# Sandwich-normalised decay attention and gated FFN layer on split fp16 operands

A Trainium2 kernel in raw Bass, and a series of changes to it. Each change is traced through the code, then its result is given.

The kernel works on units of 256 tokens: slot `s` runs attention for unit `s` and the gated FFN for unit `s - 1`, first in a lone slot 0, then in a loop body of four slots per sequence, then in four unrolled slots. Sync loads tokens into the two halves of `x_t`, restacks the heads and stores `y2`; TensorE multiplies into eight PSUM banks; ScalarE and VectorE evacuate the banks and share with GpSimd the high and low fp16 halves, masks, state updates and layer norms. Vector's `start` also splits and scales the QKV weights, and slot 0 rounds the FFN weights to fp8 values held in fp16. Every engine has its own instruction stream, and named semaphores with counts that grow over the whole run order the reads and writes that cross engines. The state is carried between chunks of 128 tokens and cleared at the end of each sequence.

## The inputs

The reference program's inputs, by name, type and shape:

~~~text
L0_attn_x: float32 [4, 1024, 512]
L0_attn_w_qkv: float32 [1536, 512]
L0_attn_b_qkv: float32 [1536]
L0_attn_w_out: float32 [512, 512]
L0_attn_b_out: float32 [512]
L0_ffn_gate_w: float32 [512, 1536]
L0_ffn_up_w: float32 [512, 1536]
L0_ffn_down_w: float32 [1536, 512]
L0_ffn_gate_scale: float32 [1536]
L0_ffn_up_scale: float32 [1536]
L0_ffn_down_scale: float32 [512]
~~~

## The kernel

This version passes the check below.

~~~python
from contextlib import ExitStack
import numpy as np
import concourse.bass as bass
from concourse import mybir
F32 = mybir.dt.float32
F16 = mybir.dt.float16
U32 = mybir.dt.uint32
ALU = mybir.AluOpType
ACT = mybir.ActivationFunctionType
AX = mybir.AxisListType
RMAX = bass.bass_isa.ReduceOp.max
P = 128
D = 512
KT = D // P
I = 1536
IT = I // P
H = 16
DH = D // H
HG = P // DH
TOK = 256
T = TOK // P
EPS = 1e-5
P_SHIFT = 20
EXPONENT = 0x7F800000
E4M3_TINY = 2.0 ** -6
E4M3_MAGIC = 1.5 * 2.0 ** 20
E4M3_NAN = float(np.float32(3.4028235e38 / 464.0))
def sandwich(nc, x, w_qkv_t, b_qk, b_v, w_out_t, b_out, gate_w, up_w, down_w, gate_s, up_s, down_s,
             mask_c, decay_q_c, decay_k_c, lam_c, eye_c, out):
    units = x.shape[0] // TOK
    per_seq = 1024 // TOK
    x_u = x.rearrange("(n t p) d -> n p t d", t=T, p=P)
    out_u = out.rearrange("(n t p) d -> n t p d", t=T, p=P)
    with ExitStack() as ctx:
        def sb(name, shape, dt=F32):
            return ctx.enter_context(nc.sbuf_tensor(name, shape, dt))
        def sem(name):
            return ctx.enter_context(nc.semaphore(name))
        wqkv_hi = sb("wqkv_hi", [P, KT, 3 * D], F16)
        wqkv_lo = sb("wqkv_lo", [P, KT, 3 * D], F16)
        wout = sb("wout", [P, KT, D])
        gate_q = sb("gate_q", [P, KT, I], F16)
        up_q = sb("up_q", [P, KT, I], F16)
        down_q = sb("down_q", [P, IT, D], F16)
        mask = sb("mask", [P, H, P])
        decay_q = sb("decay_q", [P, D])
        decay_k = sb("decay_k", [P, D])
        lam = sb("lam", [P, KT, P])
        eye = sb("eye", [P, P])
        bqk = sb("bqk", [P, 2 * KT])
        bv = sb("bv", [P, D])
        bo = sb("bo", [P, D])
        ds_t = sb("ds_t", [P, D])
        gs_t = sb("gs_t", [P, IT])
        us_t = sb("us_t", [P, IT])
        small = sb("small", [P, 48])
        eps_t = sb("eps_t", [P, 2, T])
        x_t = sb("x_t", [P, 2, T, D])
        nrm = sb("nrm", [P, T, D])
        x_hl = sb("x_hl", [P, 2, KT, TOK], F16)
        qk = sb("qk", [P, 2 * KT, TOK])
        v32 = sb("v32", [P, T, D])
        v_hl = sb("v_hl", [P, 2, T, D], F16)
        kd = sb("kd", [P, T, D])
        p32 = sb("p32", [P, 2, D])
        o32 = sb("o32", [P, T, D])
        o_t = sb("o_t", [P, T, KT, P])
        y32 = sb("y32", [P, T, D])
        state = sb("state", [P, KT, P])
        state_d = sb("state_d", [P, KT, P])
        x1 = sb("x1", [P, 2, T, D])
        stats = sb("stats", [P, 4, T, 6])
        mv = sb("mv", [P, 4, T, 2])
        rstd = sb("rstd", [P, 4, 2, T])
        att_pool = sb("att_pool", [P, KT * 3 * D])
        stacks = att_pool[:, 0:2 * H * TOK // 2].bitcast(F16).rearrange(
            "p (s h t) -> p s h t", s=2, h=H)
        split = att_pool[:, 2 * H * TOK // 2:KT * 3 * D].bitcast(F16)
        qk_hl = split.rearrange("p (s k t) -> p s k t", s=2, k=2 * KT)
        pr_hl = split.rearrange("p (s h c) -> p s h c", s=2, h=H)
        w_stage = att_pool[:, :].rearrange("p (k n) -> p k n", k=KT)
        ffn_pool = sb("ffn_pool", [P, 6656])
        h_hl = ffn_pool[:, 0:3072].bitcast(F16).rearrange("p (s k t) -> p s k t", s=2, k=IT)
        sil = ffn_pool[:, 3072:3584].rearrange("p (j t) -> p j t", j=2)
        y2 = ffn_pool[:, 3584:4608].rearrange("p (t d) -> p t d", t=T)
        h32 = ffn_pool[:, 4608:5632].rearrange("p (i n) -> p i n", i=2)
        x1_hl = ffn_pool[:, 5632:6656].bitcast(F16).rearrange("p (s k t) -> p s k t", s=2, k=KT)
        f_stage = [ffn_pool[:, 0:1536], ffn_pool[:, 1536:3072]]
        f_magic = [ffn_pool[:, 3072:4608], ffn_pool[:, 4608:6144]]
        bank = [ctx.enter_context(nc.psum_tensor(f"bank{n}", [P, D], F32)) for n in range(8)]
        b_gate, b_up, b_y, b_att = bank[0], bank[1], bank[2], bank[7]
        b_t = [bank[3], bank[4]]
        b_s = [bank[5], bank[6]]
        w_in = [sem(f"w_in{k}") for k in range(KT)]
        bias_in, tab_in, scl_in, wout_in = sem("bias_in"), sem("tab_in"), sem("scl_in"), sem("wout_in")
        f_in = [sem("f_in0"), sem("f_in1")]
        chain = sem("chain")
        w_max, w_max_all = sem("w_max"), sem("w_max_all")
        w_hi_d, w_lo_d = sem("w_hi_d"), sem("w_lo_d")
        f_magic_d, f_sum_d, f_q_d = sem("f_magic_d"), sem("f_sum_d"), sem("f_q_d")
        f_max, f_max_all, f_scale_d = sem("f_max"), sem("f_max_all"), sem("f_scale_d")
        bn_seen = sem("bn_seen")
        state_0, eps_d = sem("state_0"), sem("eps_d")
        x_in = [sem("x_in0"), sem("x_in1")]
        y2_free = sem("y2_free")
        q_stacked, k_stacked, stored = sem("q_stacked"), sem("k_stacked"), sem("stored")
        x_tr, qk_mm, v_mm, x1_tr, k_tr = sem("x_tr"), sem("qk_mm"), sem("v_mm"), sem("x1_tr"), sem("k_tr")
        score_mm, carry_mm, state_mm, att_mm = sem("score_mm"), sem("carry_mm"), sem("state_mm"), sem("att_mm")
        o_tr, out_mm, gate_mm, up_mm, down_mm = sem("o_tr"), sem("out_mm"), sem("gate_mm"), sem("up_mm"), sem("down_mm")
        x_hi_d, qk_d, qk_hi_d, v_hi_d, x1_hi_d = sem("x_hi_d"), sem("qk_d"), sem("qk_hi_d"), sem("v_hi_d"), sem("x1_hi_d")
        p_hi_d, o_t_d, silu_d, h_hi_d = sem("p_hi_d"), sem("o_t_d"), sem("silu_d"), sem("h_hi_d")
        x_lo_d, v_d, kd_d, x1_lo_d = sem("x_lo_d"), sem("v_d"), sem("kd_d"), sem("x1_lo_d")
        p_d, carry_d, state_u, o_d, h_d, y_d, y2_d = (sem("p_d"), sem("carry_d"), sem("state_u"), sem("o_d"),
                                                      sem("h_d"), sem("y_d"), sem("y2_d"))
        bn_d = [sem(f"bn_d{n}") for n in range(4)]
        mv_d = [sem(f"mv_d{n}") for n in range(4)]
        nrm_d = [sem(f"nrm_d{n}") for n in range(4)]
        qk_lo_d, v_lo_d, p_lo_d, h_lo_d = sem("qk_lo_d"), sem("v_lo_d"), sem("p_lo_d"), sem("h_lo_d")
        state_dec, x1_d, fin_d = sem("state_dec"), sem("x1_d"), sem("fin_d")
        ve_d = [sem(f"ve_d{n}") for n in range(4)]
        rs_d = [sem(f"rs_d{n}") for n in range(4)]
        N_BIAS, N_TAB, N_SCL = 2, 5, 3
        LN_X, LN_Y, LN_X1, LN_Y2 = range(4)
        last = units - 1
        def piece_in(n):
            w, k = (gate_w, up_w, down_w)[n // 4], n % 4
            if n < 8:
                return w[k * P:(k + 1) * P, :]
            return w[3 * k * P:3 * (k + 1) * P, :].rearrange("(c p) n -> p c n", p=P)
        def stage_for(n):
            return f_stage[n % 2] if n < 8 else f_stage[n % 2].rearrange("p (c n) -> p c n", n=D)
        def piece_out(n):
            if n < 8:
                return (gate_q, up_q)[n // 4][:, n % 4]
            return down_q[:, 3 * (n % 4):3 * (n % 4) + 3].rearrange("p c n -> p (c n)")
        def slots(fori, slot, start, end):
            start()
            slot(0, 0, att=True, ffn=False, nxt=True)
            with fori(0, (units - per_seq) // per_seq) as seq:
                for j in range(1, per_seq + 1):
                    slot(seq * per_seq + j, j % per_seq, att=True, ffn=True, nxt=True)
            for s in range(units - per_seq + 1, units + 1):
                slot(s, s % per_seq, att=s < units, ffn=True, nxt=s < last)
            end()
        block = ctx.enter_context(nc.Block())
        @block.sync
        def _(sp):
            def start():
                sp.sem_inc(y2_free, 1)
                sp.dma_start(x_t[:, 0], x_u[0]).then_inc(x_in[0], 16)
                for k in range(KT):
                    sp.dma_start(w_stage[:, k], w_qkv_t[k * P:(k + 1) * P, :]).then_inc(w_in[k], 16)
                sp.dma_start(bv[:, :], b_v).then_inc(bias_in, 16)
                for dst, src in ((mask[:, :, :], mask_c), (decay_q[:, :], decay_q_c),
                                 (decay_k[:, :], decay_k_c), (lam[:, :, :], lam_c)):
                    sp.dma_start(dst, src).then_inc(tab_in, 16)
                sp.dma_start(wout[:, :, :], w_out_t.rearrange("(k p) n -> p k n", p=P)).then_inc(wout_in, 16)
                sp.dma_start(bo[:, :], b_out).then_inc(wout_in, 16)
            def slot(s, m, att, ffn, nxt):
                if nxt:
                    if not (type(s) is int and s == 0):
                        sp.wait_ge(x1_d, 2 * s)
                    sp.dma_start(x_t[:, (m + 1) % 2], x_u[s + 1]).then_inc(x_in[(m + 1) % 2], 16)
                if att:
                    for which, done, parts in ((0, q_stacked, (0, 1, 0, 1)), (1, k_stacked, (0, 0, 1, 1))):
                        sp.wait_ge(qk_hi_d, 4 * s + 2 + 2 * which)
                        sp.wait_ge(qk_lo_d, 4 * s + 2 + 2 * which)
                        for j in range(HG):
                            for r in range(4):
                                sp.dma_start(stacks[DH * r:DH * (r + 1), which, j::HG, :],
                                             qk_hl[DH * j:DH * (j + 1), parts[r], KT * which:KT * (which + 1), :]
                                             ).then_inc(done, 16)
                if not ffn:
                    for n in range(2, 12):
                        sp.wait_ge(f_q_d, n - 1)
                        sp.dma_start(stage_for(n), piece_in(n)).then_inc(f_in[n % 2], 16)
                if ffn:
                    for t in range(T):
                        sp.wait_ge(fin_d, 2 * (s - 1) + t + 1)
                        sp.dma_start(out_u[s - 1, t], y2[:, t]).then_inc(stored, 16)
                    sp.wait_ge(stored, 16 * T * s)
                    sp.sem_inc(y2_free, 1)
            slots(sp.Fori, slot, start, lambda: None)
        @block.scalar
        def _(act):
            def start():
                act.dma_start(eye[:, :], eye_c).then_inc(tab_in, 16)
                act.dma_start(bqk[:, :], b_qk).then_inc(bias_in, 16)
                act.dma_start(gs_t[:, :], gate_s).then_inc(scl_in, 16)
                act.dma_start(us_t[:, :], up_s).then_inc(scl_in, 16)
                act.dma_start(ds_t[:, :], down_s).then_inc(scl_in, 16)
                for n in range(2):
                    act.dma_start(stage_for(n), piece_in(n)).then_inc(f_in[n], 16)
                split_x(0)
            def split_x(n):
                for j in range(2):
                    act.wait_ge(x_tr, 2 * n + j + 1)
                    nc.scalar.copy(x_hl[:, 0, 2 * j:2 * j + 2].rearrange("p k t -> p (k t)"),
                                   b_s[j][:, :]).then_inc(x_hi_d, 1)
            def probs_hi(s, c):
                if c:
                    act.wait_ge(att_mm, 2 * s + 1)
                for g in range(KT):
                    act.wait_ge(p_d, 8 * s + 4 * c + g + 1)
                    nc.scalar.copy(pr_hl[:, 0, 4 * g:4 * g + 4].rearrange("p h c -> p (h c)"),
                                   p32[:, g % 2]).then_inc(p_hi_d, 1)
            def silu(v, i):
                act.wait_ge(gate_mm, 6 * v + i + 1)
                if i:
                    act.wait_ge(h_d, 6 * v + i)
                for j in range(2):
                    ins = nc.scalar.activation(sil[:, j], b_gate[:, j * TOK:(j + 1) * TOK], ACT.Silu,
                                               scale=gs_t[:, 2 * i + j:2 * i + j + 1])
                ins.then_inc(silu_d, 1)
            def h_hi(v, i):
                act.wait_ge(h_d, 6 * v + i + 1)
                nc.scalar.copy(h_hl[:, 0, 2 * i:2 * i + 2].rearrange("p k t -> p (k t)"),
                               h32[:, i % 2]).then_inc(h_hi_d, 1)
            def out_t(s, c):
                act.wait_ge(o_tr, 2 * s + c + 1)
                nc.scalar.copy(o_t[:, c].rearrange("p k c -> p (k c)"), b_t[c][:, :]).then_inc(o_t_d, 1)
            def slot(s, m, att, ffn, nxt):
                v = s - 1
                if att:
                    for i in range(4):
                        act.wait_ge(qk_mm, 4 * s + i + 1)
                        for j in range(2):
                            o = 2 * i + j
                            ins = nc.scalar.activation(qk[:, o], b_t[i % 2][:, j * TOK:(j + 1) * TOK],
                                                       ACT.Identity, bias=bqk[:, o:o + 1])
                        ins.then_inc(qk_d, 1)
                        act.wait_ge(qk_d, 4 * s + i + 1)
                        nc.scalar.copy(qk_hl[:, 0, 2 * i:2 * i + 2].rearrange("p k t -> p (k t)"),
                                       qk[:, 2 * i:2 * i + 2].rearrange("p k t -> p (k t)")
                                       ).then_inc(qk_hi_d, 1)
                if ffn:
                    for j in range(2):
                        act.wait_ge(x1_tr, 2 * v + j + 1)
                        nc.scalar.copy(x1_hl[:, 0, 2 * j:2 * j + 2].rearrange("p k t -> p (k t)"),
                                       b_s[j][:, :]).then_inc(x1_hi_d, 1)
                if att:
                    for t in range(T):
                        act.wait_ge(v_d, 2 * s + t + 1)
                        nc.scalar.copy(v_hl[:, 0, t], v32[:, t]).then_inc(v_hi_d, 1)
                if ffn:
                    if type(s) is int and s == 1:
                        act.wait_ge(f_scale_d, 1)
                    silu(v, 0)
                if att:
                    probs_hi(s, 0)
                if ffn:
                    silu(v, 1)
                    h_hi(v, 0)
                    silu(v, 2)
                    h_hi(v, 1)
                if att:
                    probs_hi(s, 1)
                if ffn:
                    silu(v, 3)
                    h_hi(v, 2)
                if nxt:
                    split_x(s + 1)
                if ffn:
                    silu(v, 4)
                    h_hi(v, 3)
                if att:
                    out_t(s, 0)
                if ffn:
                    silu(v, 5)
                    h_hi(v, 4)
                    h_hi(v, 5)
                if att:
                    out_t(s, 1)
            slots(act.Fori, slot, start, lambda: None)
        @block.tensor
        def _(pe):
            def transpose_x(n):
                pe.wait_ge(nrm_d[LN_X], 2 * n + 2)
                for j in range(2):
                    for kk in range(2):
                        for t in range(T):
                            ins = nc.tensor.transpose(b_s[j][:, kk * TOK + t * P:kk * TOK + (t + 1) * P],
                                                      nrm[:, t, (2 * j + kk) * P:(2 * j + kk + 1) * P], eye[:, :])
                    ins.then_inc(x_tr, 1)
            def start():
                pe.wait_ge(tab_in, 16 * N_TAB)
                transpose_x(0)
                pe.wait_ge(state_0, 1)
            def gate_up(v, i):
                if i == 0:
                    pe.wait_ge(x1_lo_d, 2 * v + 2)
                else:
                    pe.wait_ge(silu_d, 6 * v + i)
                for w, b, done in ((gate_q, b_gate, gate_mm), (up_q, b_up, up_mm)):
                    if done is up_mm and i:
                        pe.wait_ge(h_d, 6 * v + i)
                    for j in range(2):
                        o = 2 * i + j
                        for k in range(KT):
                            for part in range(2):
                                ins = nc.tensor.matmul(b[:, j * TOK:(j + 1) * TOK], w[:, k, o * P:(o + 1) * P],
                                                       x1_hl[:, part, k], start=(k == 0 and part == 0),
                                                       stop=(k == KT - 1 and part == 1))
                    ins.then_inc(done, 1)
            def down(v, t):
                pe.wait_ge(h_hi_d, 6 * v + 6)
                pe.wait_ge(h_lo_d, 6 * v + 6)
                for k in range(IT):
                    for part in range(2):
                        ins = nc.tensor.matmul((b_gate, b_up)[t][:, :], h_hl[:, part, k, t * P:(t + 1) * P],
                                               down_q[:, k], start=(k == 0 and part == 0),
                                               stop=(k == IT - 1 and part == 1))
                ins.then_inc(down_mm, 1)
            def scores(s, c):
                if c == 0:
                    pe.wait_ge(q_stacked, 256 * s + 256)
                    pe.wait_ge(k_stacked, 256 * s + 256)
                for g in range(KT):
                    if c or g >= 2:
                        pe.wait_ge(p_d, 8 * s + 4 * c + g - 1)
                    for j in range(HG):
                        h = HG * g + j
                        ins = nc.tensor.matmul(b_s[g % 2][:, j * P:(j + 1) * P],
                                               stacks[:, 1, h, c * P:(c + 1) * P],
                                               stacks[:, 0, h, c * P:(c + 1) * P], start=True, stop=True)
                    ins.then_inc(score_mm, 1)
            def carry_and_state(s, c):
                if c == 0:
                    pe.wait_ge(kd_d, 2 * s + 2)
                else:
                    pe.wait_ge(carry_d, 2 * s + 1)
                if not (c == 0 and type(s) is int and s == 0):
                    pe.wait_ge(state_u, 2 * s + c)
                for g in range(KT):
                    ins = nc.tensor.matmul(b_t[0][:, g * P:(g + 1) * P], qk[:, g, c * P:(c + 1) * P],
                                           state[:, g], start=True, stop=True)
                ins.then_inc(carry_mm, 1)
                for g in range(KT):
                    ins = nc.tensor.matmul(b_t[1][:, g * P:(g + 1) * P], kd[:, c, g * P:(g + 1) * P],
                                           v32[:, c, g * P:(g + 1) * P], start=True, stop=True)
                ins.then_inc(state_mm, 1)
            def attend(s, c):
                pe.wait_ge(p_hi_d, 8 * s + 4 * c + 4)
                pe.wait_ge(p_lo_d, 8 * s + 4 * c + 4)
                pe.wait_ge(v_hi_d, 2 * s + c + 1)
                pe.wait_ge(v_lo_d, 2 * s + c + 1)
                if c:
                    pe.wait_ge(o_d, 2 * s + 1)
                elif not (type(s) is int and s == 0):
                    pe.wait_ge(y_d, 2 * s)
                for h in range(H):
                    for n, (a, b) in enumerate(((0, 0), (0, 1), (1, 0))):
                        ins = nc.tensor.matmul(b_att[:, h * DH:(h + 1) * DH], pr_hl[:, a, h],
                                               v_hl[:, b, c, h * DH:(h + 1) * DH], start=(n == 0), stop=(n == 2))
                ins.then_inc(att_mm, 1)
            def transpose_o(s, c):
                pe.wait_ge(o_d, 2 * s + c + 1)
                if c == 0:
                    pe.wait_ge(carry_d, 2 * s + 2)
                else:
                    pe.wait_ge(state_u, 2 * s + 2)
                for k in range(KT):
                    ins = nc.tensor.transpose(b_t[c][:, k * P:(k + 1) * P], o32[:, c, k * P:(k + 1) * P], eye[:, :])
                ins.then_inc(o_tr, 1)
            def project(s, c):
                pe.wait_ge(o_t_d, 2 * s + c + 1)
                if c:
                    pe.wait_ge(o_d, 2 * s + 2)
                elif not (type(s) is int and s == 0):
                    pe.wait_ge(y_d, 2 * s)
                for k in range(KT):
                    ins = nc.tensor.matmul((b_y, b_att)[c][:, :], o_t[:, c, k], wout[:, k], start=(k == 0),
                                           stop=(k == KT - 1))
                ins.then_inc(out_mm, 1)
            def slot(s, m, att, ffn, nxt):
                v = s - 1
                first = type(s) is int and s == 0
                if att:
                    pe.wait_ge(x_lo_d, 2 * s + 2)
                    for i in range(4):
                        if i >= 2:
                            pe.wait_ge(qk_d, 4 * s + i - 1)
                        elif not first:
                            pe.wait_ge(o_t_d, 2 * s - 1 + i)
                        for j in range(2):
                            o = 2 * i + j
                            for k in range(KT):
                                if first and i == 0 and j == 0:
                                    pe.wait_ge(w_hi_d, k + 1)
                                    pe.wait_ge(w_lo_d, k + 1)
                                for n, (a, b) in enumerate(((0, 0), (0, 1), (1, 0))):
                                    ins = nc.tensor.matmul(b_t[i % 2][:, j * TOK:(j + 1) * TOK],
                                                           (wqkv_hi, wqkv_lo)[a][:, k, o * P:(o + 1) * P],
                                                           x_hl[:, b, k], start=(k == 0 and n == 0),
                                                           stop=(k == KT - 1 and n == 2))
                        ins.then_inc(qk_mm, 1)
                if ffn:
                    pe.wait_ge(nrm_d[LN_X1], 2 * v + 2)
                    for j in range(2):
                        if not att:
                            pe.wait_ge(p_d, 8 * v + 7 + j)
                        for kk in range(2):
                            for t in range(T):
                                ins = nc.tensor.transpose(b_s[j][:, kk * TOK + t * P:kk * TOK + (t + 1) * P],
                                                          nrm[:, t, (2 * j + kk) * P:(2 * j + kk + 1) * P], eye[:, :])
                        ins.then_inc(x1_tr, 1)
                if att:
                    for t in range(T):
                        pe.wait_ge(qk_d, 4 * s + 3 + t)
                        for k in range(KT):
                            for n, (a, b) in enumerate(((0, 0), (0, 1), (1, 0))):
                                ins = nc.tensor.matmul(b_t[t][:, :], x_hl[:, b, k, t * P:(t + 1) * P],
                                                       (wqkv_hi, wqkv_lo)[a][:, k, 2 * D:3 * D],
                                                       start=(k == 0 and n == 0), stop=(k == KT - 1 and n == 2))
                        ins.then_inc(v_mm, 1)
                    for c in range(T):
                        pe.wait_ge(v_d, 2 * s + c + 1)
                        for g in range(KT):
                            ins = nc.tensor.transpose(b_t[c][:, g * P:(g + 1) * P],
                                                      qk[:, KT + g, c * P:(c + 1) * P], eye[:, :])
                        ins.then_inc(k_tr, 1)
                if ffn:
                    gate_up(v, 0)
                if att:
                    if ffn:
                        pe.wait_ge(x1_lo_d, 2 * v + 2)
                    scores(s, 0)
                if ffn:
                    gate_up(v, 1)
                if att:
                    carry_and_state(s, 0)
                if ffn:
                    gate_up(v, 2)
                if att:
                    attend(s, 0)
                    scores(s, 1)
                if ffn:
                    gate_up(v, 3)
                if att:
                    carry_and_state(s, 1)
                if nxt:
                    pe.wait_ge(p_d, 8 * s + 8)
                    transpose_x(s + 1)
                if ffn:
                    gate_up(v, 4)
                if att:
                    transpose_o(s, 0)
                    attend(s, 1)
                if ffn:
                    gate_up(v, 5)
                for t in range(T):
                    if att:
                        if t:
                            transpose_o(s, 1)
                        elif first:
                            pe.wait_ge(wout_in, 32)
                        project(s, t)
                    if ffn:
                        down(v, t)
            slots(pe.Fori, slot, start, lambda: None)
        @block.gpsimd
        def _(pool):
            def inverse_std(ln, val, cols):
                nc.gpsimd.tensor_tensor(rstd[:, ln, 0, cols], mv[:, ln, cols, 1], eps_t[:, 0, cols],
                                        ALU.add).then_inc(ve_d[ln], 1)
                pool.wait_ge(ve_d[ln], val)
                nc.gpsimd.tensor_tensor(rstd[:, ln, 1, cols], rstd[:, ln, 0, cols], eps_t[:, 1, cols],
                                        ALU.pow).then_inc(rs_d[ln], 1)
            def inverse_std_x(n):
                pool.wait_ge(mv_d[LN_X], 2 * n + 2)
                inverse_std(LN_X, n + 1, slice(0, T))
            def start():
                nc.gpsimd.memset(eps_t[:, 0, :], EPS).then_inc(eps_d, 1)
                nc.gpsimd.memset(eps_t[:, 1, :], -0.5).then_inc(eps_d, 1)
                nc.gpsimd.memset(state[:, :, :], 0.0).then_inc(state_0, 1)
                pool.wait_ge(eps_d, 2)
                inverse_std_x(0)
                pool.wait_ge(w_max, 1)
                nc.gpsimd.partition_all_reduce(small[:, 6:7], small[:, 5:6], P, RMAX).then_inc(w_max_all, 1)
                pool.wait_ge(state_0, 1)
            def quant_sum(n):
                pool.wait_ge(f_magic_d, n + 1)
                nc.gpsimd.tensor_tensor(f_stage[n % 2], f_stage[n % 2], f_magic[n % 2], ALU.add
                                        ).then_inc(f_sum_d, 1)
            def h_lo(v, i):
                pool.wait_ge(h_hi_d, 6 * v + i + 1)
                nc.gpsimd.tensor_tensor(h_hl[:, 1, 2 * i:2 * i + 2].rearrange("p k t -> p (k t)"), h32[:, i % 2],
                                        h_hl[:, 0, 2 * i:2 * i + 2].rearrange("p k t -> p (k t)"),
                                        ALU.subtract).then_inc(h_lo_d, 1)
            def state_decay(s, c):
                if not (c == 0 and type(s) is int and s == 0):
                    pool.wait_ge(state_u, 2 * s + c)
                nc.gpsimd.tensor_tensor(state_d[:, :, :], state[:, :, :], lam[:, :, :], ALU.mult
                                        ).then_inc(state_dec, 1)
            def probs_lo(s, c):
                for g in range(KT):
                    pool.wait_ge(p_hi_d, 8 * s + 4 * c + g + 1)
                    nc.gpsimd.tensor_tensor(pr_hl[:, 1, 4 * g:4 * g + 4].rearrange("p h c -> p (h c)"), p32[:, g % 2],
                                            pr_hl[:, 0, 4 * g:4 * g + 4].rearrange("p h c -> p (h c)"),
                                            ALU.subtract).then_inc(p_lo_d, 1)
            def slot(s, m, att, ffn, nxt):
                v = s - 1
                first = type(s) is int and s == 0
                if att:
                    for i in range(4):
                        pool.wait_ge(qk_hi_d, 4 * s + i + 1)
                        nc.gpsimd.tensor_tensor(qk_hl[:, 1, 2 * i:2 * i + 2].rearrange("p k t -> p (k t)"),
                                                qk[:, 2 * i:2 * i + 2].rearrange("p k t -> p (k t)"),
                                                qk_hl[:, 0, 2 * i:2 * i + 2].rearrange("p k t -> p (k t)"),
                                                ALU.subtract).then_inc(qk_lo_d, 1)
                    for t in range(T):
                        pool.wait_ge(v_hi_d, 2 * s + t + 1)
                        nc.gpsimd.tensor_tensor(v_hl[:, 1, t], v32[:, t], v_hl[:, 0, t], ALU.subtract
                                                ).then_inc(v_lo_d, 1)
                    if first:
                        pool.wait_ge(tab_in, 16 * N_TAB)
                    state_decay(s, 0)
                if nxt:
                    inverse_std_x(s + 1)
                if not ffn:
                    for n in range(4):
                        quant_sum(n)
                if att:
                    probs_lo(s, 0)
                if ffn:
                    h_lo(v, 0)
                    h_lo(v, 1)
                if not ffn:
                    for n in range(4, 8):
                        quant_sum(n)
                if att:
                    state_decay(s, 1)
                    probs_lo(s, 1)
                if ffn:
                    for i in range(2, 6):
                        h_lo(v, i)
                if not ffn:
                    for n in range(8, 12):
                        quant_sum(n)
                for t in range(T):
                    if att:
                        pool.wait_ge(mv_d[LN_Y], 2 * s + t + 1)
                        inverse_std(LN_Y, 2 * s + t + 1, slice(t, t + 1))
                        pool.wait_ge(nrm_d[LN_Y], 2 * s + t + 1)
                        nc.gpsimd.tensor_tensor(x1[:, m % 2, t], x_t[:, m % 2, t], y32[:, t], ALU.add
                                                ).then_inc(x1_d, 1)
                        pool.wait_ge(mv_d[LN_X1], 2 * s + t + 1)
                        inverse_std(LN_X1, 2 * s + t + 1, slice(t, t + 1))
                    if ffn:
                        pool.wait_ge(mv_d[LN_Y2], 2 * v + t + 1)
                        inverse_std(LN_Y2, 2 * v + t + 1, slice(t, t + 1))
                        pool.wait_ge(nrm_d[LN_Y2], 2 * v + t + 1)
                        nc.gpsimd.tensor_tensor(y2[:, t], x1[:, (m + 1) % 2, t], y2[:, t], ALU.add
                                                ).then_inc(fin_d, 1)
                if not ffn:
                    pool.wait_ge(f_max, 1)
                    nc.gpsimd.partition_all_reduce(small[:, 24:28], small[:, 20:24], P, RMAX).then_inc(f_max_all, 1)
            slots(pool.Fori, slot, start, lambda: None)
        @block.vector
        def _(dve):
            links = [0]
            def link(ins):
                links[0] += 1
                ins.then_inc(chain, 1)
                dve.wait_ge(chain, links[0])
            def col(a, n=1):
                return small[:, a:a + n]
            def power_of_two(dst, src, low, high):
                link(nc.vector.tensor_scalar(dst.bitcast(U32), src.bitcast(U32), EXPONENT, None, ALU.bitwise_and))
                link(nc.vector.tensor_scalar(dst, dst, low, high, ALU.max, ALU.min))
            def prepare_qkv():
                for k in range(KT):
                    dve.wait_ge(w_in[k], 16)
                    nc.vector.tensor_reduce(col(k), w_stage[:, k], AX.X, ALU.max, apply_absolute_value=True)
                dve.wait_ge(bias_in, 16 * N_BIAS)
                nc.vector.tensor_reduce(col(7), bqk[:, :], AX.X, ALU.max, apply_absolute_value=True)
                link(nc.vector.tensor_reduce(col(8), bv[:, :], AX.X, ALU.max, apply_absolute_value=True))
                link(nc.vector.tensor_tensor(col(7), col(7), col(8), ALU.max))
                link(nc.vector.tensor_scalar(col(4), col(7), 1.0 / 256.0, None, ALU.mult))
                nc.vector.tensor_reduce(col(5), col(0, 5), AX.X, ALU.max).then_inc(w_max, 1)
                dve.wait_ge(w_max_all, 1)
                power_of_two(col(9), col(6), 2.0 ** -30, 2.0 ** 35)
                link(nc.vector.tensor_scalar(col(10), col(9), 2.0 ** -5, None, ALU.mult))
                link(nc.vector.reciprocal(col(11), col(10)))
                for k in range(KT):
                    nc.vector.tensor_scalar(wqkv_hi[:, k], w_stage[:, k], col(11), None, ALU.mult).then_inc(w_hi_d, 1)
                    dve.wait_ge(w_hi_d, k + 1)
                    nc.vector.scalar_tensor_tensor(out=wqkv_lo[:, k], in0=w_stage[:, k], scalar=col(11),
                                                   in1=wqkv_hi[:, k], op0=ALU.mult, op1=ALU.subtract
                                                   ).then_inc(w_lo_d, 1)
                nc.vector.tensor_scalar(bqk[:, :], bqk[:, :], col(11), None, ALU.mult)
                nc.vector.tensor_scalar(bv[:, :], bv[:, :], col(11), None, ALU.mult)
                link(nc.vector.tensor_tensor(col(12), col(10), col(10), ALU.mult))
                link(nc.vector.scalar_tensor_tensor(out=col(13), in0=col(12), scalar=2.0 ** P_SHIFT, in1=col(10),
                                                    op0=ALU.mult, op1=ALU.mult))
            def quant(n):
                w, magic, q = f_stage[n % 2], f_magic[n % 2], piece_out(n)
                dve.wait_ge(f_in[n % 2], 16 * (n // 2 + 1))
                link(nc.vector.tensor_scalar(magic.bitcast(U32), w.bitcast(U32), EXPONENT, None, ALU.bitwise_and))
                nc.vector.tensor_scalar(magic, magic, E4M3_TINY, E4M3_MAGIC, ALU.max, ALU.mult
                                        ).then_inc(f_magic_d, 1)
                if n:
                    quant_end(n - 1)
            def quant_end(n):
                w, magic, q = f_stage[n % 2], f_magic[n % 2], piece_out(n)
                dve.wait_ge(f_sum_d, n + 1)
                link(nc.vector.tensor_tensor(q, w, magic, ALU.subtract))
                nan = magic.bitcast(F16)[:, 0:I]
                link(nc.vector.tensor_scalar(nan, q, E4M3_NAN, 0.0, ALU.mult, ALU.mult))
                nc.vector.tensor_tensor(q, q, nan, ALU.add).then_inc(f_q_d, 1)
                if n < 8:
                    dve.wait_ge(f_q_d, n + 1)
                    link(nc.vector.tensor_reduce(col(28 + n), q, AX.X, ALU.max, apply_absolute_value=True))
            def scale_h():
                dve.wait_ge(scl_in, 16 * N_SCL)
                nc.vector.tensor_reduce(col(20), col(28, 4), AX.X, ALU.max)
                nc.vector.tensor_reduce(col(21), col(32, 4), AX.X, ALU.max)
                nc.vector.tensor_reduce(col(22), gs_t[:, :], AX.X, ALU.max, apply_absolute_value=True)
                nc.vector.tensor_reduce(col(23), us_t[:, :], AX.X, ALU.max, apply_absolute_value=True
                                        ).then_inc(f_max, 1)
                dve.wait_ge(f_max_all, 1)
                link(nc.vector.tensor_tensor(col(36), col(24), col(25), ALU.mult))
                link(nc.vector.tensor_tensor(col(37), col(26), col(27), ALU.mult))
                link(nc.vector.scalar_tensor_tensor(out=col(38), in0=col(36), scalar=float(D * D), in1=col(37),
                                                    op0=ALU.mult, op1=ALU.mult))
                power_of_two(col(39), col(38), 2.0 ** -60, 2.0 ** 100)
                link(nc.vector.tensor_scalar(col(40), col(39), 2.0 ** -14, None, ALU.mult))
                link(nc.vector.reciprocal(col(41), col(40)))
                nc.vector.tensor_scalar(us_t[:, :], us_t[:, :], col(41), None, ALU.mult)
                link(nc.vector.tensor_scalar(ds_t[:, :], ds_t[:, :], col(40), None, ALU.mult))
            def moments(ln, val, src, t):
                nc.vector.bn_stats(stats[:, ln, t], src).then_inc(bn_d[ln], 1)
                dve.wait_ge(bn_d[ln], val)
                dve.sem_inc(bn_seen, 1)
                nc.vector.bn_aggr(mv[:, ln, t], stats[:, ln, t]).then_inc(mv_d[ln], 1)
            def normalise(ln, dst, src, t):
                nc.vector.tensor_scalar(dst, src, mv[:, ln, t, 0:1], rstd[:, ln, 1, t:t + 1], ALU.subtract,
                                        ALU.mult).then_inc(nrm_d[ln], 1)
            def moments_x(n, par):
                dve.wait_ge(x_in[par], 8 * (n - par) + 16)
                for t in range(T):
                    moments(LN_X, 2 * n + t + 1, x_t[:, par, t], t)
            def normalise_x(n, par):
                dve.wait_ge(rs_d[LN_X], n + 1)
                for t in range(T):
                    normalise(LN_X, nrm[:, t], x_t[:, par, t], t)
            def x_lo(n):
                for j in range(2):
                    dve.wait_ge(x_hi_d, 2 * n + j + 1)
                    nc.vector.tensor_tensor(x_hl[:, 1, 2 * j:2 * j + 2].rearrange("p k t -> p (k t)"), b_s[j][:, :],
                                            x_hl[:, 0, 2 * j:2 * j + 2].rearrange("p k t -> p (k t)"),
                                            ALU.subtract).then_inc(x_lo_d, 1)
            def start():
                moments_x(0, 0)
                normalise_x(0, 0)
                prepare_qkv()
                x_lo(0)
            def masked(s, c):
                for g in range(KT):
                    dve.wait_ge(score_mm, 8 * s + 4 * c + g + 1)
                    if not (type(s) is int and s == 0 and c == 0 and g < 2):
                        dve.wait_ge(p_lo_d, 8 * s + 4 * c + g - 1)
                    nc.vector.tensor_tensor(p32[:, g % 2], b_s[g % 2][:, :],
                                            mask[:, HG * g:HG * (g + 1)].rearrange("p h c -> p (h c)"),
                                            ALU.mult).then_inc(p_d, 1)
            def product(v, i):
                dve.wait_ge(up_mm, 6 * v + i + 1)
                dve.wait_ge(silu_d, 6 * v + i + 1)
                if i >= 2:
                    dve.wait_ge(h_lo_d, 6 * v + i - 1)
                for j in range(2):
                    ins = nc.vector.scalar_tensor_tensor(out=h32[:, i % 2, j * TOK:(j + 1) * TOK],
                                                         in0=b_up[:, j * TOK:(j + 1) * TOK],
                                                         scalar=us_t[:, 2 * i + j:2 * i + j + 1], in1=sil[:, j],
                                                         op0=ALU.mult, op1=ALU.mult)
                ins.then_inc(h_d, 1)
            def carry_and_state(s, c, m):
                dve.wait_ge(carry_mm, 2 * s + c + 1)
                nc.vector.tensor_tensor(o32[:, c], b_t[0][:, :], decay_q[:, :], ALU.mult).then_inc(carry_d, 1)
                dve.wait_ge(state_mm, 2 * s + c + 1)
                dve.wait_ge(state_dec, 2 * s + c + 1)
                if m == per_seq - 1 and c == T - 1:
                    nc.vector.memset(state[:, :, :], 0.0).then_inc(state_u, 1)
                else:
                    for j in range(HG):
                        r = slice(DH * j, DH * (j + 1))
                        ins = nc.vector.tensor_tensor(
                            state[r, :, r], b_t[1][r, :].rearrange("p (g n) -> p g n", g=KT)[:, :, r],
                            state_d[r, :, r], ALU.add)
                    ins.then_inc(state_u, 1)
            def out_sum(s, c):
                dve.wait_ge(att_mm, 2 * s + c + 1)
                dve.wait_ge(carry_d, 2 * s + c + 1)
                nc.vector.tensor_tensor(o32[:, c], b_att[:, :], o32[:, c], ALU.add).then_inc(o_d, 1)
            def slot(s, m, att, ffn, nxt):
                v = s - 1
                first = type(s) is int and s == 0
                if ffn:
                    for j in range(2):
                        dve.wait_ge(x1_hi_d, 2 * v + j + 1)
                        nc.vector.tensor_tensor(x1_hl[:, 1, 2 * j:2 * j + 2].rearrange("p k t -> p (k t)"),
                                                b_s[j][:, :],
                                                x1_hl[:, 0, 2 * j:2 * j + 2].rearrange("p k t -> p (k t)"),
                                                ALU.subtract).then_inc(x1_lo_d, 1)
                if att:
                    for t in range(T):
                        dve.wait_ge(v_mm, 2 * s + t + 1)
                        nc.vector.tensor_tensor(v32[:, t], b_t[t][:, :], bv[:, :], ALU.add).then_inc(v_d, 1)
                    if first:
                        dve.wait_ge(tab_in, 16 * N_TAB)
                    for c in range(T):
                        dve.wait_ge(k_tr, 2 * s + c + 1)
                        nc.vector.tensor_tensor(kd[:, c], b_t[c][:, :], decay_k[:, :], ALU.mult).then_inc(kd_d, 1)
                if nxt:
                    moments_x(s + 1, (m + 1) % 2)
                if ffn:
                    product(v, 0)
                else:
                    for n in range(4):
                        quant(n)
                if att:
                    masked(s, 0)
                if ffn:
                    product(v, 1)
                if att:
                    carry_and_state(s, 0, m)
                if nxt:
                    if ffn:
                        dve.wait_ge(x1_tr, 2 * v + 2)
                    normalise_x(s + 1, (m + 1) % 2)
                if ffn:
                    product(v, 2)
                else:
                    for n in range(4, 8):
                        quant(n)
                if att:
                    out_sum(s, 0)
                    masked(s, 1)
                if ffn:
                    product(v, 3)
                if att:
                    carry_and_state(s, 1, m)
                if nxt:
                    x_lo(s + 1)
                if ffn:
                    product(v, 4)
                if att:
                    out_sum(s, 1)
                if ffn:
                    product(v, 5)
                else:
                    for n in range(8, 12):
                        quant(n)
                    quant_end(11)
                for t in range(T):
                    if att:
                        dve.wait_ge(out_mm, 2 * s + t + 1)
                        if first and t == 0:
                            dve.wait_ge(wout_in, 32)
                        if not first:
                            dve.wait_ge(x1_d, 2 * s)
                        nc.vector.scalar_tensor_tensor(out=y32[:, t], in0=(b_y, b_att)[t][:, :], scalar=col(13),
                                                       in1=bo[:, :], op0=ALU.mult, op1=ALU.add).then_inc(y_d, 1)
                        dve.wait_ge(y_d, 2 * s + t + 1)
                        moments(LN_Y, 2 * s + t + 1, y32[:, t], t)
                        dve.wait_ge(rs_d[LN_Y], 2 * s + t + 1)
                        normalise(LN_Y, y32[:, t], y32[:, t], t)
                        dve.wait_ge(x1_d, 2 * s + t + 1)
                        moments(LN_X1, 2 * s + t + 1, x1[:, m % 2, t], t)
                        dve.wait_ge(rs_d[LN_X1], 2 * s + t + 1)
                        normalise(LN_X1, nrm[:, t], x1[:, m % 2, t], t)
                    if ffn:
                        dve.wait_ge(down_mm, 2 * v + t + 1)
                        dve.wait_ge(y2_free, v + 1)
                        nc.vector.tensor_tensor(y2[:, t], (b_gate, b_up)[t][:, :], ds_t[:, :], ALU.mult
                                                ).then_inc(y2_d, 1)
                        dve.wait_ge(y2_d, 2 * v + t + 1)
                        moments(LN_Y2, 2 * v + t + 1, y2[:, t], t)
                        dve.wait_ge(rs_d[LN_Y2], 2 * v + t + 1)
                        normalise(LN_Y2, y2[:, t], y2[:, t], t)
                if not ffn:
                    scale_h()
            slots(dve.Fori, slot, start, lambda: None)
CONSTS = {}
def constants():
    first = 2.0 ** (-2.0 ** (-(np.log2(H) - 3)))
    slopes = np.array([first ** (i + 1) for i in range(H)], dtype=np.float32)
    lam = np.exp(-slopes).astype(np.float64)
    pos = np.arange(P, dtype=np.float64)
    diff = pos[None, :] - pos[:, None]
    mask = np.where(diff[:, None, :] >= 0, lam[None, :, None] ** np.maximum(diff, 0.0)[:, None, :], 0.0)
    per_channel = np.repeat(lam, DH)
    rows = (lam ** P).reshape(H // HG, HG).repeat(DH, axis=1).T
    return {
        "mask_c": mask * 2.0 ** -P_SHIFT,
        "decay_q_c": per_channel[None, :] ** (pos[:, None] + 1) * 2.0 ** -P_SHIFT,
        "decay_k_c": per_channel[None, :] ** (P - 1 - pos[:, None]),
        "lam_c": np.repeat(rows[:, :, None], P, axis=2),
        "eye_c": np.eye(P),
    }
def kernel(L0_attn_x, L0_attn_w_qkv, L0_attn_b_qkv, L0_attn_w_out, L0_attn_b_out, L0_ffn_gate_w, L0_ffn_up_w,
           L0_ffn_down_w, L0_ffn_gate_scale, L0_ffn_up_scale, L0_ffn_down_scale):
    import concourse.bacc as bacc
    from concourse.bass_utils import run_bass_kernel_spmd
    def rows(a):
        return np.broadcast_to(a[None, :], (P, a.shape[0]))
    def columns(a):
        return a.reshape(-1, P).T
    x = np.asarray(L0_attn_x)
    b_qkv = np.asarray(L0_attn_b_qkv)
    laid = {
        "x": x.reshape(-1, D),
        "w_qkv_t": np.asarray(L0_attn_w_qkv).T,
        "b_qk": columns(b_qkv[:2 * D]),
        "b_v": rows(b_qkv[2 * D:]),
        "w_out_t": np.asarray(L0_attn_w_out).T,
        "b_out": rows(np.asarray(L0_attn_b_out)),
        "gate_w": np.asarray(L0_ffn_gate_w),
        "up_w": np.asarray(L0_ffn_up_w),
        "down_w": np.asarray(L0_ffn_down_w),
        "gate_s": columns(np.asarray(L0_ffn_gate_scale)),
        "up_s": columns(np.asarray(L0_ffn_up_scale)),
        "down_s": rows(np.asarray(L0_ffn_down_scale)),
    }
    laid.update({name: a.astype(np.float32) for name, a in constants().items()})
    nc = bacc.Bacc("TRN2", target_bir_lowering=False, num_devices=1)
    arrays, args = {}, {}
    for name, a in laid.items():
        a = np.ascontiguousarray(a)
        arrays[f"in_{name}"] = a
        args[name] = nc.dram_tensor(f"in_{name}", a.shape, mybir.dt.from_np(a.dtype), kind="ExternalInput").ap()
    args["out"] = nc.dram_tensor("out_x", (x.shape[0] * x.shape[1], D), F32, kind="ExternalOutput").ap()
    sandwich(nc, **args)
    r = run_bass_kernel_spmd(nc, [arrays], core_ids=[0])
    return r.results[0]["out_x"].reshape(x.shape)
~~~

## The check

Each version is built for the chip and then run in the instruction-level simulator with its race detector on. The run must end, and the outputs must be finite and agree with the reference within bounds. A version can fail by a data race (a PSUM bank conflict among them), a semaphore race, a deadlock, NaN or inf, wrong values, a read of memory that it has not written, or a refusal by the build. The simulator fills memory that was never written with NaN and refuses most reads of bytes that still belong to an earlier tile.

## Change 1, to the kernel above

~~~diff
--- before.py
+++ after.py
@@ -146,7 +146,6 @@
         @block.sync
         def _(sp):
             def start():
-                sp.sem_inc(y2_free, 1)
                 sp.dma_start(x_t[:, 0], x_u[0]).then_inc(x_in[0], 16)
                 for k in range(KT):
                     sp.dma_start(w_stage[:, k], w_qkv_t[k * P:(k + 1) * P, :]).then_inc(w_in[k], 16)
~~~

The change drops the increment of `y2_free` that the sync queue makes in `start`, leaving only the one after each unit's stores. Two things are to be checked: whether the first `y2_free` wait, for `v + 1` with `v` at 0, is met by an increment that does not itself depend on that write of `y2`, and whether each later write of `y2` follows the stores that read it.

In `slot` the sync queue runs `sp.sem_inc(y2_free, 1)` after `sp.wait_ge(stored, 16 * T * s)`, and this is now the only increment of `y2_free`. Ahead of it stand the stores of unit `s - 1`, the first behind `sp.wait_ge(fin_d, 2 * (s - 1) + t + 1)`, which is 1 in slot 1. GpSimd raises `fin_d` only after `pool.wait_ge(mv_d[LN_Y2], 2 * v + t + 1)`, and that count comes from the `bn_aggr` which Vector queues behind its write of `y2[:, t]`. The write stands behind `dve.wait_ge(y2_free, v + 1)`: 1 is asked at `v` = 0 and the count is 0. Vector waits for sync, sync for GpSimd, GpSimd for Vector.

TensorE runs into slot 2 and stops as well. `pe.wait_ge(nrm_d[LN_X1], 2 * v + 2)` asks for 4, while Vector, halted in slot 1 after `t` = 0's attention part, has given 2 + 1 = 3.

At the second place the count after slot `s` is `s`, so `v + 1` now stands for unit `v`'s own stores. Earlier stores are covered, but every write waits on itself, and unit 0 is the first.

Verdict: it deadlocks.

Result: the version deadlocked.

~~~text
DeadlockException: Deadlock detected!
simulate(): machine quiescent with 35 timeline(s) still parked — deadlock:
  core 0 I-2623: parked on DeviceAcquire { device: Engine { engine: PE, component: WAIT_STAGE }, role: OTHER, parts: DeviceParts { mask: 65535, mode: 0 } }
  core 0 I-2623: parked on SemWait { wait: SyncWait { sync_type: semaphore, id: 174, ant_name: Some("nrm_d2"), wait_mode: sem_ge_reg, wait_value: None, wait_reg: Some("PE_tmp_1851") }, receive_overhead_ns: 29 }
  core 0 I-2624: parked on DeviceAcquire { device: Engine { engine: PE, component: WAIT_STAGE }, role: OTHER, parts: DeviceParts { mask: 65535, mode: 0 } }
  core 0 I-2625: parked on DeviceAcquire { device: Engine { engine: PE, component: WAIT_STAGE }, role: OTHER, parts: DeviceParts { mask: 65535, mode: 0 } }
[cut]
~~~

## Change 2, to the kernel above

~~~diff
--- before.py
+++ after.py
@@ -99,11 +99,8 @@
         w_hi_d, w_lo_d = sem("w_hi_d"), sem("w_lo_d")
         f_magic_d, f_sum_d, f_q_d = sem("f_magic_d"), sem("f_sum_d"), sem("f_q_d")
         f_max, f_max_all, f_scale_d = sem("f_max"), sem("f_max_all"), sem("f_scale_d")
-        bn_seen = sem("bn_seen")
         state_0, eps_d = sem("state_0"), sem("eps_d")
-        x_in = [sem("x_in0"), sem("x_in1")]
-        y2_free = sem("y2_free")
-        q_stacked, k_stacked, stored = sem("q_stacked"), sem("k_stacked"), sem("stored")
+        x_in, q_stacked, k_stacked, stored = sem("x_in"), sem("q_stacked"), sem("k_stacked"), sem("stored")
         x_tr, qk_mm, v_mm, x1_tr, k_tr = sem("x_tr"), sem("qk_mm"), sem("v_mm"), sem("x1_tr"), sem("k_tr")
         score_mm, carry_mm, state_mm, att_mm = sem("score_mm"), sem("carry_mm"), sem("state_mm"), sem("att_mm")
         o_tr, out_mm, gate_mm, up_mm, down_mm = sem("o_tr"), sem("out_mm"), sem("gate_mm"), sem("up_mm"), sem("down_mm")
@@ -146,8 +143,7 @@
         @block.sync
         def _(sp):
             def start():
-                sp.sem_inc(y2_free, 1)
-                sp.dma_start(x_t[:, 0], x_u[0]).then_inc(x_in[0], 16)
+                sp.dma_start(x_t[:, 0], x_u[0]).then_inc(x_in, 16)
                 for k in range(KT):
                     sp.dma_start(w_stage[:, k], w_qkv_t[k * P:(k + 1) * P, :]).then_inc(w_in[k], 16)
                 sp.dma_start(bv[:, :], b_v).then_inc(bias_in, 16)
@@ -160,7 +156,7 @@
                 if nxt:
                     if not (type(s) is int and s == 0):
                         sp.wait_ge(x1_d, 2 * s)
-                    sp.dma_start(x_t[:, (m + 1) % 2], x_u[s + 1]).then_inc(x_in[(m + 1) % 2], 16)
+                    sp.dma_start(x_t[:, (m + 1) % 2], x_u[s + 1]).then_inc(x_in, 16)
                 if att:
                     for which, done, parts in ((0, q_stacked, (0, 1, 0, 1)), (1, k_stacked, (0, 0, 1, 1))):
                         sp.wait_ge(qk_hi_d, 4 * s + 2 + 2 * which)
@@ -178,9 +174,9 @@
                     for t in range(T):
                         sp.wait_ge(fin_d, 2 * (s - 1) + t + 1)
                         sp.dma_start(out_u[s - 1, t], y2[:, t]).then_inc(stored, 16)
-                    sp.wait_ge(stored, 16 * T * s)
-                    sp.sem_inc(y2_free, 1)
-            slots(sp.Fori, slot, start, lambda: None)
+            def end():
+                sp.wait_ge(stored, 16 * T * units)
+            slots(sp.Fori, slot, start, end)
         @block.scalar
         def _(act):
             def start():
@@ -206,7 +202,7 @@
                                    p32[:, g % 2]).then_inc(p_hi_d, 1)
             def silu(v, i):
                 act.wait_ge(gate_mm, 6 * v + i + 1)
-                if i:
+                if not (type(v) is int and v == 0 and i == 0):
                     act.wait_ge(h_d, 6 * v + i)
                 for j in range(2):
                     ins = nc.scalar.activation(sil[:, j], b_gate[:, j * TOK:(j + 1) * TOK], ACT.Silu,
@@ -289,7 +285,9 @@
             def gate_up(v, i):
                 if i == 0:
                     pe.wait_ge(x1_lo_d, 2 * v + 2)
-                else:
+                    if not (type(v) is int and v == 0):
+                        pe.wait_ge(y2_d, 2 * v)
+                elif not (type(v) is int and v == 0 and i == 0):
                     pe.wait_ge(silu_d, 6 * v + i)
                 for w, b, done in ((gate_q, b_gate, gate_mm), (up_q, b_up, up_mm)):
                     if done is up_mm and i:
@@ -630,14 +628,16 @@
                 link(nc.vector.tensor_scalar(ds_t[:, :], ds_t[:, :], col(40), None, ALU.mult))
             def moments(ln, val, src, t):
                 nc.vector.bn_stats(stats[:, ln, t], src).then_inc(bn_d[ln], 1)
+                if type(val) is not int:
+                    val = dve.snap(val)
+                dve.wait_ge(state_0, 1)
                 dve.wait_ge(bn_d[ln], val)
-                dve.sem_inc(bn_seen, 1)
                 nc.vector.bn_aggr(mv[:, ln, t], stats[:, ln, t]).then_inc(mv_d[ln], 1)
             def normalise(ln, dst, src, t):
                 nc.vector.tensor_scalar(dst, src, mv[:, ln, t, 0:1], rstd[:, ln, 1, t:t + 1], ALU.subtract,
                                         ALU.mult).then_inc(nrm_d[ln], 1)
             def moments_x(n, par):
-                dve.wait_ge(x_in[par], 8 * (n - par) + 16)
+                dve.wait_ge(x_in, 16 * n + 16)
                 for t in range(T):
                     moments(LN_X, 2 * n + t + 1, x_t[:, par, t], t)
             def normalise_x(n, par):
@@ -666,8 +666,11 @@
             def product(v, i):
                 dve.wait_ge(up_mm, 6 * v + i + 1)
                 dve.wait_ge(silu_d, 6 * v + i + 1)
-                if i >= 2:
-                    dve.wait_ge(h_lo_d, 6 * v + i - 1)
+                if not (type(v) is int and v == 0 and i < 2):
+                    if i < 2:
+                        dve.wait_ge(h_lo_d, 6 * v)
+                    else:
+                        dve.wait_ge(h_lo_d, 6 * v + i - 1)
                 for j in range(2):
                     ins = nc.vector.scalar_tensor_tensor(out=h32[:, i % 2, j * TOK:(j + 1) * TOK],
                                                          in0=b_up[:, j * TOK:(j + 1) * TOK],
@@ -771,7 +774,8 @@
                         normalise(LN_X1, nrm[:, t], x1[:, m % 2, t], t)
                     if ffn:
                         dve.wait_ge(down_mm, 2 * v + t + 1)
-                        dve.wait_ge(y2_free, v + 1)
+                        if not (type(v) is int and v == 0):
+                            dve.wait_ge(stored, 16 * T * v)
                         nc.vector.tensor_tensor(y2[:, t], (b_gate, b_up)[t][:, :], ds_t[:, :], ALU.mult
                                                 ).then_inc(y2_d, 1)
                         dve.wait_ge(y2_d, 2 * v + t + 1)
~~~

The change removes `y2_free` and `bn_seen`, merges the `x_in` pair, snaps the count in `moments`, and rewrites waits in `silu`, `gate_up`, `product` and the `y2` write. Two things are to be checked: whether `x_in` reaching `16 * n + 16` proves that unit `n`'s load has landed, and whether `bn_aggr` starts only after its `bn_stats` has written `stats`, with registers sufficing for each snapped `val`.

`start` on the sync queue issues `sp.dma_start(x_t[:, 0], x_u[0]).then_inc(x_in, 16)`, and slot 0 issues unit 1's load into `x_t[:, 1]` with the same semaphore. For `s` = 0 the line `sp.wait_ge(x1_d, 2 * s)` is skipped and `start` holds no wait, so both loads can be in flight together. Vector's `dve.wait_ge(x_in, 16 * n + 16)` asks for 16 at `n` = 0.

The Trainium skill's page "DMA: Bandwidth & Descriptors" states that each of a load's engines adds one when its own share has landed, and that a second load on the same semaphore can fill the count. Eight engines finished with both loads give 8 * 2 = 16, while eight others still owe rows of `x_t[:, 0]`. Unit 1's increments are not ordered behind the wait they can meet, and on a chip `bn_stats` can read `x_t[:, 0]` before its load has landed.

The second place stands. `dve.wait_ge(bn_d[ln], val)` still precedes `bn_aggr`, only `bn_stats` raises `bn_d[ln]`, and each snapped `val` has that one wait as its reader, so one such register is live at a time.

Verdict: it fails with a semaphore race.

Result: the version failed with a semaphore race.

~~~text
SemaphoreRace: SP (I-64) increments semaphore 123:x_in from 16 to 32 and is not ordered after DVE (I-7439)'s wait for it >= 16, which can be met by SP (I-52) (incremented it to 16) and also by this update: on hardware the wait may pass after either.
~~~

## Change 3, to the kernel above

~~~diff
--- before.py
+++ after.py
@@ -102,7 +102,6 @@
         bn_seen = sem("bn_seen")
         state_0, eps_d = sem("state_0"), sem("eps_d")
         x_in = [sem("x_in0"), sem("x_in1")]
-        y2_free = sem("y2_free")
         q_stacked, k_stacked, stored = sem("q_stacked"), sem("k_stacked"), sem("stored")
         x_tr, qk_mm, v_mm, x1_tr, k_tr = sem("x_tr"), sem("qk_mm"), sem("v_mm"), sem("x1_tr"), sem("k_tr")
         score_mm, carry_mm, state_mm, att_mm = sem("score_mm"), sem("carry_mm"), sem("state_mm"), sem("att_mm")
@@ -146,7 +145,6 @@
         @block.sync
         def _(sp):
             def start():
-                sp.sem_inc(y2_free, 1)
                 sp.dma_start(x_t[:, 0], x_u[0]).then_inc(x_in[0], 16)
                 for k in range(KT):
                     sp.dma_start(w_stage[:, k], w_qkv_t[k * P:(k + 1) * P, :]).then_inc(w_in[k], 16)
@@ -178,9 +176,9 @@
                     for t in range(T):
                         sp.wait_ge(fin_d, 2 * (s - 1) + t + 1)
                         sp.dma_start(out_u[s - 1, t], y2[:, t]).then_inc(stored, 16)
-                    sp.wait_ge(stored, 16 * T * s)
-                    sp.sem_inc(y2_free, 1)
-            slots(sp.Fori, slot, start, lambda: None)
+            def end():
+                sp.wait_ge(stored, 16 * T * units)
+            slots(sp.Fori, slot, start, end)
         @block.scalar
         def _(act):
             def start():
@@ -289,7 +287,9 @@
             def gate_up(v, i):
                 if i == 0:
                     pe.wait_ge(x1_lo_d, 2 * v + 2)
-                else:
+                    if not (type(v) is int and v == 0):
+                        pe.wait_ge(y2_d, 2 * v)
+                elif not (type(v) is int and v == 0 and i == 0):
                     pe.wait_ge(silu_d, 6 * v + i)
                 for w, b, done in ((gate_q, b_gate, gate_mm), (up_q, b_up, up_mm)):
                     if done is up_mm and i:
@@ -666,8 +666,11 @@
             def product(v, i):
                 dve.wait_ge(up_mm, 6 * v + i + 1)
                 dve.wait_ge(silu_d, 6 * v + i + 1)
-                if i >= 2:
-                    dve.wait_ge(h_lo_d, 6 * v + i - 1)
+                if not (type(v) is int and v == 0 and i < 2):
+                    if i < 2:
+                        dve.wait_ge(h_lo_d, 6 * v)
+                    else:
+                        dve.wait_ge(h_lo_d, 6 * v + i - 1)
                 for j in range(2):
                     ins = nc.vector.scalar_tensor_tensor(out=h32[:, i % 2, j * TOK:(j + 1) * TOK],
                                                          in0=b_up[:, j * TOK:(j + 1) * TOK],
@@ -771,7 +774,8 @@
                         normalise(LN_X1, nrm[:, t], x1[:, m % 2, t], t)
                     if ffn:
                         dve.wait_ge(down_mm, 2 * v + t + 1)
-                        dve.wait_ge(y2_free, v + 1)
+                        if not (type(v) is int and v == 0):
+                            dve.wait_ge(stored, 16 * T * v)
                         nc.vector.tensor_tensor(y2[:, t], (b_gate, b_up)[t][:, :], ds_t[:, :], ALU.mult
                                                 ).then_inc(y2_d, 1)
                         dve.wait_ge(y2_d, 2 * v + t + 1)
~~~

The change replaces `y2_free` with direct waits on `stored`, adds a closing wait in `end`, and adds waits on `y2_d` in `gate_up` and `h_lo_d` in `product`. Two things are to be checked: whether `stored` at `16 * T * v` means all earlier stores have finished reading `y2`, and whether the `y2_d` and `h_lo_d` counts are always reached without the work that waits on them.

Stores raise `stored` by 16, two per unit, so units 0 to `v - 1` give `16 * T * v`. Unit `v`'s first store needs `fin_d` at `2 * v + 1`, which needs unit `v`'s `y2[:, 0]`, written behind the wait. At `t` = 0 only earlier stores can have counted, and all of them must have; at `t` = 1 the same count has already been seen. Those stores hang on `fin_d` up to `2 * v`, from slots Vector has passed. In the loop's first slot the count asked is 0.

`gate_up` asks `y2_d` for `2 * v`. Vector itself waits for that count at unit `v - 1`, `t` = 1, through `dve.wait_ge(y2_d, 2 * v + t + 1)`, before it queues the `x1_lo_d` work that `gate_up` awaits first.

`product` asks `h_lo_d` for `6 * v`, six per earlier unit. `down` for unit `v - 1` waited for `pe.wait_ge(h_lo_d, 6 * v + 6)`, the same number, and Vector waited for its `down_mm` in the slot before. Neither count needs unit `v`'s work, and `elif` still covers every `i` above 0.

Verdict: it passes the check.

Result: the version passed the check.

## Change 4, on top of change 3

~~~diff
--- before.py
+++ after.py
@@ -204,7 +204,7 @@
                                    p32[:, g % 2]).then_inc(p_hi_d, 1)
             def silu(v, i):
                 act.wait_ge(gate_mm, 6 * v + i + 1)
-                if i:
+                if not (type(v) is int and v == 0 and i == 0):
                     act.wait_ge(h_d, 6 * v + i)
                 for j in range(2):
                     ins = nc.scalar.activation(sil[:, j], b_gate[:, j * TOK:(j + 1) * TOK], ACT.Silu,
@@ -666,11 +666,8 @@
             def product(v, i):
                 dve.wait_ge(up_mm, 6 * v + i + 1)
                 dve.wait_ge(silu_d, 6 * v + i + 1)
-                if not (type(v) is int and v == 0 and i < 2):
-                    if i < 2:
-                        dve.wait_ge(h_lo_d, 6 * v)
-                    else:
-                        dve.wait_ge(h_lo_d, 6 * v + i - 1)
+                if i >= 2:
+                    dve.wait_ge(h_lo_d, 6 * v + i - 1)
                 for j in range(2):
                     ins = nc.vector.scalar_tensor_tensor(out=h32[:, i % 2, j * TOK:(j + 1) * TOK],
                                                          in0=b_up[:, j * TOK:(j + 1) * TOK],
~~~

The change makes `silu` wait on `h_d` for its first tile too, outside a literal unit 0, and drops `product`'s `h_lo_d` wait for `i` below 2. Two things are to be checked: whether `product` overwrites `h32` at `i` of 0 and 1 only after the previous unit's `h_lo` has read it, and whether `h_d` reaches `6 * v` without needing the `silu` that waits for it.

`product` writes `h32[:, i % 2]`, so `i` = 0 and 1 reuse the halves that `h_lo(v - 1, 4)` and `h_lo(v - 1, 5)` read on GpSimd. Those raise `h_lo_d` to `6 * v`. TensorE's `down` for unit `v - 1` starts only after `h_lo_d` and `h_hi_d` are both at that number, so GpSimd's and ScalarE's reads of `h32` are done. Vector then passes `dve.wait_ge(down_mm, 2 * v + t + 1)` for unit `v - 1` in slot `s - 1`, and `product(v, 0)` comes later on the same queue. The overwrite follows the reads without a wait of its own.

`h_d` is raised once by each `product`, six times a unit, so units 0 to `v - 1` bring it to `6 * v`. The last of these, `product(v - 1, 5)`, needs `up_mm` and `silu_d` at `6 * v`, both from unit `v - 1`. ScalarE itself already waited for `h_d` at `6 * v` in `h_hi(v - 1, 5)`, earlier on its queue than `silu(v, 0)`. In the loop's first slot the count asked is 0. The new wait therefore always passes.

Verdict: it passes the check.

Result: the version passed the check.
